# A change to a kernel

A Trainium2 kernel in Tile. Each change is traced through the code before it is run; then its result is given, and at the end why.

## The inputs

From the reference program:

~~~python
kernel_name = 'mk_decoder_postln_d1_seqx_r8_986c12'
~~~

The reference program's inputs, by name, type and shape:

~~~text
x: float32 [8, 128, 512]
ctx_4096: float32 [8, 128, 512]
mask_BxSxS2_ff0: float32 [8, 128, 128]
L0_attn_w_qkv: float32 [1536, 512]
L0_attn_b_qkv: float32 [1536]
L0_attn_w_out: float32 [512, 512]
L0_attn_b_out: float32 [512]
L0_xattn_wq: float32 [512, 4096]
L0_xattn_wk: float32 [512, 1024]
L0_xattn_wv: float32 [512, 1024]
L0_xattn_wo: float32 [4096, 512]
L0_ffn_gate_w: float32 [512, 8]
L0_ffn_up_w: float32 [512, 1024]
L0_ffn_down_w: float32 [1024, 512]
L0_ffn_fc1_w: float32 [512, 256]
L0_ffn_fc2_w: float32 [256, 512]
L0_ffn_expert_w: float32 [256, 256]
L0_ffn_ln_gamma: float32 [512]
L0_ffn_ln_beta: float32 [512]
~~~

## The kernel

This version passes the check below.

~~~python
from contextlib import ExitStack
import numpy as np
import concourse.bass as bass
import concourse.tile as tile
from concourse import mybir
from concourse._compat import with_exitstack
F32 = mybir.dt.float32
F32R = mybir.dt.float32r
BF16 = mybir.dt.bfloat16
AF = mybir.ActivationFunctionType
ALU = mybir.AluOpType
PSUM = bass.MemoryType.PSUM
DRAM = bass.MemoryType.DRAM
P = 128
B, S, D = 8, 128, 512
NT = B * S
KC = D // P
NH, HD = 32, 16
NG, GH = 8, 4
EPS = 1e-5
def bc(ap, axis, n):
    v = ap.unsqueeze(axis)
    shape = list(v.shape)
    shape[axis] = n
    return v.broadcast_to(shape)
@with_exitstack
def decoder_layer(ctx: ExitStack, tc: tile.TileContext, a, out):
    nc = tc.nc
    const = ctx.enter_context(tc.tile_pool(name="const", bufs=1))
    stage = ctx.enter_context(tc.tile_pool(name="stage", bufs=4))
    act = ctx.enter_context(tc.tile_pool(name="act", bufs=4))
    tok = ctx.enter_context(tc.tile_pool(name="tok", bufs=9))
    small = ctx.enter_context(tc.tile_pool(name="small", bufs=4))
    dram = ctx.enter_context(tc.tile_pool(name="scratch", bufs=1, space=DRAM))
    ps = ctx.enter_context(tc.tile_pool(name="ps", bufs=1, space=PSUM))
    nc.scalar.preload_act_table_set("natural_log_exp_and_others")
    eps = const.tile([P, 1], F32, name="eps")
    nc.vector.memset(eps, EPS)
    def col(name, src, n):
        t = const.tile([P, n], F32, name=name)
        nc.sync.dma_start(out=t, in_=src)
        return t
    def row(pool, name, src):
        t = pool.tile([P, D], F32, name=name)
        nc.sync.dma_start(out=t, in_=src.partition_broadcast(P))
        return t
    def f(t):
        return t.bitcast(F32)
    def split(src, hi, lo, lo_eng=None):
        nc.scalar.copy(hi, src)
        (lo_eng or nc.vector).tensor_tensor(lo, src, f(hi), ALU.subtract)
    def load_split(src, hi, lo, lo_eng=None, shape=None):
        shape = list(shape or src.shape)
        r = stage.tile([P, 512], F32, tag="raw", name="raw")
        n = 1
        for s in shape[1:]:
            n *= s
        v = r[:, :n]
        if len(shape) == 3:
            v = v.rearrange("p (a b) -> p a b", a=shape[1])
        nc.sync.dma_start(out=v, in_=src)
        split(v, hi, lo, lo_eng or nc.gpsimd)
    def mm3(po, pairs):
        n = len(pairs)
        for i, ((wh, wl), (xh, xl)) in enumerate(pairs):
            nc.tensor.matmul(po, wh, xh, start=i == 0, stop=False)
            nc.tensor.matmul(po, wh, xl, start=False, stop=False)
            nc.tensor.matmul(po, wl, xh, start=False, stop=i == n - 1)
    def psum(tag, bufs, n=512):
        return ps.tile([P, n], F32, tag=tag, bufs=bufs, name=f"ps_{tag}")
    def feature_major(src, pool, tag, bufs, halves, hf):
        hi = pool.tile([P, KC, 512], F32R, tag=tag, bufs=bufs, name="xT_h")
        lo = pool.tile([P, KC, 512], F32R, tag=tag, bufs=bufs, name="xT_l")
        for kc in range(KC):
            load_split(
                src[kc * P : (kc + 1) * P, hf * 512 : (hf + 1) * 512],
                hi[:, kc, :],
                lo[:, kc, :],
                nc.vector,
            )
        halves.append((hi, lo))
    def rstd_of(mv, name):
        v = mv[:, 1:2]
        r = small.tile([P, 1], F32, tag="rs0", name=f"{name}_r0")
        nc.scalar.activation(r, v, AF.Ln, bias=eps)
        nc.scalar.activation(r, r, AF.Exp, scale=-0.5)
        ve = small.tile([P, 1], F32, tag="rs1", name=f"{name}_ve")
        nc.vector.tensor_scalar(ve, v, EPS, -0.5, ALU.add, ALU.mult)
        t = small.tile([P, 1], F32, tag="rs2", name=f"{name}_t")
        nc.vector.tensor_scalar(t, r, r, ve, ALU.mult, ALU.mult)
        o = small.tile([P, 1], F32, tag="rs3", name=f"{name}_r")
        nc.vector.tensor_scalar(o, t, 1.5, r, ALU.add, ALU.mult)
        return o
    def moments(src, name):
        st = small.tile([P, 6], F32, tag="bst", name=f"{name}_st")
        nc.vector.bn_stats(st, src)
        mv = small.tile([P, 2], F32, tag="bmv", name=f"{name}_mv")
        nc.vector.bn_aggr(mv, st)
        return mv[:, 0:1], rstd_of(mv, name)
    def layernorm(dst, src, name):
        mean, r = moments(src, name)
        nc.vector.tensor_scalar(dst, src, mean, r, ALU.subtract, ALU.mult)
    def transpose4(src, tag, bufs):
        pt = psum(tag, bufs)
        for c in range(4):
            nc.tensor.transpose(pt[:, c * P : (c + 1) * P], src[:, c * P : (c + 1) * P], ident)
        return pt.rearrange("p (c n) -> p c n", c=4)
    def transpose_split(src, hi, lo, tag, bufs):
        split(transpose4(src, tag, bufs), hi, lo)
    zero = const.tile([P, 256], BF16, name="zero")
    nc.vector.memset(zero, 0.0)
    pz = psum("w", 1)
    for _ in range(14):
        nc.tensor.matmul(pz[:, 0:256], zero[:, 0:P], zero, start=True, stop=True)
    kscr = dram.tile([NG, 2, P, 512], F32, name="kscr")
    vscr = dram.tile([B, S, NG * P], F32, name="vscr")
    qscr = dram.tile([4, 2, 2, P, 512], F32, name="qscr")
    sscr = dram.tile([4, 2, 2, P, 512], F32, name="sscr")
    def rope(sw, pq, cos, sin, dst):
        nc.scalar.copy(sw[0:64, :], pq[64:128, :])
        nc.scalar.copy(sw[64:128, :], pq[0:64, :])
        v = lambda x: x.rearrange("p (b n) -> p b n", b=4)
        nc.vector.tensor_tensor(v(dst), v(pq), bc(cos, 1, 4), ALU.mult)
        nc.gpsimd.tensor_tensor(v(sw), v(sw), bc(sin, 1, 4), ALU.mult)
        nc.vector.tensor_tensor(dst, dst, sw, ALU.add)
    saw = tc.alloc_tile_pool(name="saw", bufs=1, side="right")
    ce = tc.alloc_tile_pool(name="ce", bufs=1)
    with tc.tile_pool(name="kv", bufs=1) as kv:
        cT, WK, WV = [], [], []
        def load_wk(g):
            wh = kv.tile([P, KC, P], F32R, tag="wk", bufs=16, name="wk_h")
            wl = kv.tile([P, KC, P], F32R, tag="wk", bufs=16, name="wk_l")
            load_split(a["wk"][:, g * P : (g + 1) * P].rearrange("(kc p) n -> p kc n", p=P), wh, wl, nc.vector)
            WK.append((wh, wl))
        def load_wv(c):
            wh = kv.tile([P, KC, 512], F32R, tag="wv", bufs=4, name="wv_h")
            wl = kv.tile([P, KC, 512], F32R, tag="wv", bufs=4, name="wv_l")
            for kc in range(KC):
                load_split(a["wv"][kc * P : (kc + 1) * P, c * 512 : (c + 1) * 512],
                           wh[:, kc, :], wl[:, kc, :], nc.vector)
            WV.append((wh, wl))
        def k_unit(hf, g):
            wh, wl = WK[g]
            pk = psum("a", 2)
            mm3(pk, [((wh[:, kc, :], wl[:, kc, :]), (cT[hf][0][:, kc, :], cT[hf][1][:, kc, :])) for kc in range(KC)])
            t = kv.tile([P, 512], F32, tag="rope_t", bufs=2, name="rope_t")
            rope(kv.tile([P, 512], F32, tag="rope_s", bufs=2, name="rope_s"), pk, cos_k, sin_k, t)
            nc.sync.dma_start(out=kscr[g, hf], in_=t)
        def v_unit(b, c):
            wh, wl = WV[c]
            xh, xl = cT[b // 4]
            sl = slice((b % 4) * P, (b % 4 + 1) * P)
            pv = psum("a", 2)
            mm3(pv, [((xh[:, kc, sl], xl[:, kc, sl]), (wh[:, kc, :], wl[:, kc, :])) for kc in range(KC)])
            vs = kv.tile([P, 512], F32, tag="vs", bufs=3, name="vs")
            nc.scalar.copy(vs, pv)
            nc.sync.dma_start(out=vscr[b, :, c * 512 : (c + 1) * 512], in_=vs)
        load_wk(0)
        feature_major(a["ctxT"], kv, "ctx", 4, cT, 0)
        load_wk(1)
        cos_k = col("cos_k", a["c_cos_k"], S)
        sin_k = col("sin_k", a["c_sin_k"], S)
        load_wv(0)
        for g in range(2, 5):
            load_wk(g)
        load_wv(1)
        for g in range(5, NG):
            load_wk(g)
        feature_major(a["ctxT"], kv, "ctx", 4, cT, 1)
        k_unit(0, 0)
        for g in range(1, NG):
            k_unit(0, g)
            v_unit((g - 1) % 4, (g - 1) // 4)
        k_unit(1, 0)
        v_unit(3, 1)
        for g in range(1, NG):
            k_unit(1, g)
            v_unit(4 + (g - 1) % 4, (g - 1) // 4)
        v_unit(7, 1)
    cos_q = col("cos_q", a["c_cos_q"], S)
    sin_q = col("sin_q", a["c_sin_q"], S)
    ident = col("ident", a["c_ident"], P)
    x1T = []
    x1 = []
    sd = tc.alloc_tile_pool(name="sd", bufs=1, side="right", reuse_waits="tile")
    sa = tc.alloc_tile_pool(name="sa", bufs=1, reuse_waits="tile")
    xT = []
    wv_h = saw.tile([P, KC, 512], F32R, tag="wbig", bufs=2, name="wv_h")
    wv_l = saw.tile([P, KC, 512], F32R, tag="wbig", bufs=2, name="wv_l")
    for kc in range(KC):
        load_split(a["wqkvT"][kc * P : (kc + 1) * P, 2 * D : 3 * D], wv_h[:, kc, :], wv_l[:, kc, :])
    feature_major(a["xT"], act, "act", 4, xT, 0)
    feature_major(a["xT"], act, "act", 4, xT, 1)
    bq = col("bqk", a["b_qkv"][0 : 2 * D].rearrange("(t p) -> p t", p=P), 8)
    bv = row(saw, "bv", a["b_qkv"][2 * D : 3 * D])
    bo = row(sd, "bo", a["b_out"])
    W = {}
    def load_wqk(t):
        W[t] = []
        for j in range(2):
            wh = saw.tile([P, KC, P], F32R, tag="wqk", bufs=4, name="wqk_h")
            wl = saw.tile([P, KC, P], F32R, tag="wqk", bufs=4, name="wqk_l")
            c0 = j * D + t * P
            load_split(a["wqkvT"][:, c0 : c0 + P].rearrange("(kc p) n -> p kc n", p=P), wh, wl)
            W[t].append((wh, wl))
    load_wqk(0)
    NK = 2
    kS = []
    for i in range(NK):
        t = sa.tile([96, 16, 2 * S], F32R, name=f"kS{i}")
        nc.gpsimd.memset(f(t), 0.0)
        kS.append(t)
    def qk_unit(t, hf, j):
        wh, wl = W[t][j]
        pq = psum("a", 2)
        mm3(pq, [((wh[:, kc, :], wl[:, kc, :]), (xT[hf][0][:, kc, :], xT[hf][1][:, kc, :])) for kc in range(KC)])
        h = sa.tile([P, 512], F32R, tag="qk", bufs=4, name="qk_h")
        l = sa.tile([P, 512], F32R, tag="qk", bufs=4, name="qk_l")
        bcol = bq[:, j * 4 + t : j * 4 + t + 1]
        nc.scalar.activation(h, pq, AF.Identity, bias=bcol)
        nc.vector.scalar_tensor_tensor(l, pq, bcol, f(h), ALU.add, ALU.subtract)
        for z, x in enumerate((h, l)):
            nc.sync.dma_start(out=(sscr if j else qscr)[t, hf, z], in_=f(x))
    for j in range(2):
        qk_unit(0, 0, j)
    VW = 32
    V = sa.tile([P, B, NH * 18 + VW - 18], F32, name="V")
    nc.gpsimd.memset(V, 1.0)
    for b in range(B):
        xh, xl = xT[b // 4]
        sl = slice((b % 4) * P, (b % 4 + 1) * P)
        pv = psum("a", 2)
        mm3(pv, [((xh[:, kc, sl], xl[:, kc, sl]), (wv_h[:, kc, :], wv_l[:, kc, :])) for kc in range(KC)])
        v3 = lambda x: x.rearrange("p (h d) -> p h d", h=NH)
        nc.vector.tensor_tensor(v3(V[:, b, 0 : NH * 18])[:, :, 0:16], v3(pv), v3(bv), ALU.add)
    for j in range(2):
        qk_unit(0, 1, j)
    O = [tok.tile([P, D], F32, tag="tok", name="O") for _ in range(B)]
    units = [(t, b) for t in range(4) for b in range(B)]
    AL, QS, KS, PR, PT, OT, OS = {}, {}, {}, {}, {}, {}, {}
    AO = psum("o", 1)
    def load_stack(k):
        t, hf = k // 2, k % 2
        if hf == 0:
            AL[t] = sa.tile([P, 8, S], F32, tag="alibi", bufs=2, name="alibi")
            nc.sync.dma_start(out=AL[t], in_=a["c_alibi"][:, t * 8 : (t + 1) * 8, :])
        qs = sa.tile([96, 4, 512], F32R, tag="qs", bufs=2, name="qs")
        for blk, z in enumerate((0, 0, 1)):
            nc.sync.dma_start(
                out=f(qs)[blk * 32 : blk * 32 + 32],
                in_=qscr[t, hf, z].rearrange("(r j) n -> r j n", j=4))
        QS[t, hf] = qs
        ks = kS[k % NK]
        for blk, z in enumerate((0, 1, 0)):
            for s in range(2):
                p0 = blk * 32 + s * 16
                nc.sync.dma_start(
                    out=f(ks)[p0 : p0 + 16, :, s * S : (s + 1) * S],
                    in_=sscr[t, hf, z, s * 64 : s * 64 + 64].rearrange("(d j) (b n) -> d (j b) n", j=4, b=4))
        KS[t, hf] = ks
    def sA(n):
        t, b = units[n]
        qs, ks, al = QS[t, b // 4], KS[t, b // 4], AL[t]
        nm = small.tile([P, 8], F32, tag="nm", name="nm")
        ns = sa.tile([P, 8, S], F32, tag="ns", bufs=2, name="ns")
        for jj in range(2):
            pS = psum("s", 2)
            for j in range(2):
                nc.tensor.matmul(
                    pS[:, j * 256 : j * 256 + 256], qs[:, jj * 2 + j, (b % 4) * S : (b % 4 + 1) * S],
                    ks[:, (jj * 2 + j) * 4 + b % 4, :], start=True, stop=True)
            for h4 in range(4):
                h = jj * 4 + h4
                nc.vector.tensor_tensor_reduce(
                    ns[:, h, :], pS[:, h4 * S : (h4 + 1) * S], al[:, h, :],
                    -0.25, 3.0e38, ALU.add, ALU.min, nm[:, h : h + 1])
            hs = slice(jj * 4, jj * 4 + 4)
            nc.gpsimd.tensor_tensor(ns[:, hs, :], ns[:, hs, :], bc(nm[:, hs], 2, S), ALU.subtract)
            nc.scalar.activation(ns[:, hs, :], ns[:, hs, :], AF.Exp, scale=-1.0)
        PR[n] = ns
    def sB(n):
        pT = sa.tile([P, 8, S], F32, tag="pT", bufs=2, name="pT")
        for j in range(2):
            sl = slice(j * 4, j * 4 + 4)
            nc.scalar.copy(pT[:, sl, :], transpose4(PR[n][:, sl, :].rearrange("p h n -> p (h n)"), "t", 2))
        PT[n] = pT
    def sC(n):
        t, b = units[n]
        pO = AO[:, 0:256]
        for z in range(2):
            for j in range(4):
                h = z * 4 + j
                c0 = (t * 8 + h) * 18
                nc.tensor.matmul(pO[32 * j : 32 * j + 32, z * S : z * S + S], V[:, b, c0 : c0 + VW], PT[n][:, h, :],
                                 start=True, stop=True)
        oS = sa.tile([P, 256], F32, tag="oS", bufs=2, name="oS")
        nc.scalar.copy(oS, pO)
        OS[n] = oS
    def sE(n):
        t, b = units[n]
        pT = AO[:, 256:512]
        for z in range(2):
            nc.tensor.transpose(pT[:, z * S : z * S + S], OS[n][:, z * S : z * S + S], ident)
        o3 = pT.rearrange("p (h d) -> p h d", d=32)
        rc = small.tile([P, 8], F32, tag="rc", name="rc")
        nc.vector.reciprocal(rc, o3[:, :, 16])
        nc.vector.tensor_tensor(
            O[b][:, t * P : (t + 1) * P].rearrange("p (h d) -> p h d", d=16), o3[:, :, 0:16], bc(rc, 2, 16), ALU.mult)
    WOUT = []
    def load_wout():
        wh = saw.tile([P, KC, 512], F32R, tag="wbig", bufs=2, name="wout_h")
        wl = saw.tile([P, KC, 512], F32R, tag="wbig", bufs=2, name="wout_l")
        for kc in range(KC):
            load_split(a["woutT"][kc * P : (kc + 1) * P, :], wh[:, kc, :], wl[:, kc, :])
        WOUT.extend((wh, wl))
    RES = {}
    def sD0(b):
        res = sd.tile([P, D], F32, tag="res", bufs=2, name="res")
        nc.sync.dma_start(out=res, in_=a["x"][b])
        nc.gpsimd.tensor_tensor(res, res, bo, ALU.add)
        RES[b] = res
    def sD1(b):
        if b % 4 == 0:
            x1T.append((act.tile([P, KC, 512], F32R, tag="act", bufs=4, name="x1T_h"),
                        act.tile([P, KC, 512], F32R, tag="act", bufs=4, name="x1T_l")))
        oh = sd.tile([P, KC, P], F32R, tag="oth", bufs=1, name="oT_h")
        ol = sd.tile([P, KC, P], F32R, tag="otl", bufs=1, name="oT_l")
        transpose_split(O[b], oh, ol, "w", 1)
        OT[b] = oh, ol
    def sD2(b):
        oh, ol = OT[b]
        wh, wl = WOUT
        res = RES[b]
        po = psum("a", 2)
        mm3(po, [((oh[:, kc, :], ol[:, kc, :]), (wh[:, kc, :], wl[:, kc, :])) for kc in range(KC)])
        nc.vector.tensor_tensor(res, po, res, ALU.add)
        xb = tok.tile([P, D], F32, tag="tok", name="x1")
        layernorm(xb, res, "ln1")
        x1.append(xb)
    def sD3(b):
        sl = slice((b % 4) * P, (b % 4 + 1) * P)
        transpose_split(x1[b], x1T[b // 4][0][:, :, sl], x1T[b // 4][1][:, :, sl], "w", 1)
    NU = len(units)
    for k in range(NK):
        load_stack(k)
    def drain(n):
        if 0 <= n - 30 < B:
            sD3(n - 30)
        if 0 <= n - 28 < B:
            sD2(n - 28)
        if 0 <= n - 27 < B:
            sD1(n - 27)
        if 0 <= n - 26 < B:
            sD0(n - 26)
    NUC = NG * B
    POOLS = {"ce": ce}
    KINDS = {
        "wq0": ("ce", 4), "wq1": ("ca", 4), "k": ("ca", 3), "v": ("ca", 6), "ns": ("ca", 3), "pt": ("ca", 4),
        "ot": ("ca", 4), "rope_s": ("ca", 2), "q": ("ca", 10), "wo0": ("ca", 8), "fy": ("ca", 4), "fz": ("ca", 2),
        "wo1": ("cb", 8), "fx": ("cb", 10),
    }
    def ct(kind, name, shape=(P, 512), dtype=F32R):
        pool, n = KINDS[kind]
        return POOLS[pool].tile(list(shape), dtype, tag=kind, bufs=n, name=name)
    WQ = {}
    flip = [0]
    def lo_engine():
        flip[0] += 1
        return nc.vector if flip[0] % 2 and flip[0] < 24 else nc.gpsimd
    def load_wq(g, h):
        kind = "wq0" if h < 2 else "wq1"
        wh, wl = ct(kind, "wq_h", (P, KC, P)), ct(kind, "wq_l", (P, KC, P))
        c0 = (g * GH + h) * P
        load_split(a["wq"][:, c0 : c0 + P].rearrange("(kc p) n -> p kc n", p=P), wh, wl, lo_engine())
        WQ[g, h] = wh, wl
    for n in range(-1, NU + 2):
        if 0 <= n < NU:
            sB(n)
        if n + 1 < NU:
            sA(n + 1)
            t, b = units[n + 1]
            if b == 0 and t < 3:
                load_wqk(t + 1)
            if b == 0 and t == 2:
                load_wout()
            k = t * 2 + b // 4 + NK
            if b % 4 == 3 and k < 8:
                load_stack(k)
        if 0 <= n - 1 < NU:
            sC(n - 1)
        if 0 <= n - 2 < NU:
            sE(n - 2)
        if 0 <= n < NU:
            t, b = units[n]
            if t < 3 and b < 4:
                qk_unit(t + 1, b // 2, b % 2)
        drain(n)
        if n in (20, 22):
            load_wq(0, (n - 20) // 2)
    sa.release()
    ca = tc.alloc_tile_pool(name="ca", bufs=1, reuse_waits="tile")
    POOLS["ca"] = ca
    WO, Q, KV = {}, {}, {}
    CP, CT, CO = {}, {}, {}
    def load_wo(g, h):
        kind = f"wo{g % 2}"
        wh, wl = ct(kind, "wo_h"), ct(kind, "wo_l")
        r0 = (g * GH + h) * P
        load_split(a["wo"][r0 : r0 + P, :], wh, wl, lo_engine())
        WO[g, h] = wh, wl
    def load_kv(u):
        g, hf = u // 2, u % 2
        k = ct("k", "k", (P, 512), F32)
        nc.sync.dma_start(out=k, in_=kscr[g, hf])
        vh = ct("v", "v_h", (P, 4, P), F32R)
        vl = ct("v", "v_l", (P, 4, P), F32R)
        load_split(vscr[hf * 4 : hf * 4 + 4, :, g * P : (g + 1) * P].rearrange("b k n -> k b n"), vh, vl)
        KV[u] = k, vh, vl
    def loads(k):
        if not 0 <= k < NUC:
            return
        u, h = k // 4, k % 4
        if u % 2 == 0:
            load_wq(u // 2, h)
            load_wo(u // 2, h)
        if h == 0:
            load_kv(u)
    def q_unit(k):
        if not 0 <= k < NUC:
            return
        u, h = k // 4, k % 4
        g, hf = u // 2, u % 2
        wh, wl = WQ[g, h]
        pq = psum("a", 2)
        mm3(pq, [((wh[:, kc, :], wl[:, kc, :]), (x1T[hf][0][:, kc, :], x1T[hf][1][:, kc, :])) for kc in range(KC)])
        Q[u, h] = ct("q", "q", dtype=F32)
        rope(ct("rope_s", "rope_s", dtype=F32), pq, cos_q, sin_q, Q[u, h])
    def cA(n):
        if not 0 <= n < NUC:
            return
        u, i = n // 4, n % 4
        b = (u % 2) * 4 + i
        k = KV[u][0]
        sl = slice(i * S, (i + 1) * S)
        mask = ca.tile([P, S], F32, tag="mask", bufs=2, name="mask")
        nc.sync.dma_start(out=mask, in_=a["mask"][b])
        nm = small.tile([P, GH], F32, tag="cnm", name="cnm")
        sm = small.tile([P, GH], F32, tag="csm", name="csm")
        ns = ct("ns", "ns", (P, GH, S), F32)
        pS = psum("s", 2)
        for h in range(GH):
            o = pS[:, h * S : (h + 1) * S]
            nc.tensor.matmul(o, Q[u, h][:, sl], k[:, sl], start=True, stop=True)
            nc.vector.tensor_tensor_reduce(
                ns[:, h, :], o, mask, -1.0, 3.0e38, ALU.add, ALU.min, nm[:, h : h + 1])
        for h in range(GH):
            nc.scalar.activation(ns[:, h, :], ns[:, h, :], AF.Exp, bias=nm[:, h : h + 1], scale=-1.0,
                                 accum_out=sm[:, h : h + 1])
        rc = small.tile([P, GH], F32, tag="crc", name="crc")
        nc.vector.reciprocal(rc, sm)
        nc.vector.tensor_tensor(ns, ns, bc(rc, 2, S), ALU.mult)
        CP[n] = ns
    def cB(n):
        if not 0 <= n < NUC:
            return
        pth = ct("pt", "pt_h", (P, GH, S), F32R)
        ptl = ct("pt", "pt_l", (P, GH, S), F32R)
        transpose_split(CP[n].rearrange("p h n -> p (h n)"), pth, ptl, "t", 2)
        CT[n] = pth, ptl
    def cC(n):
        if not 0 <= n < NUC:
            return
        u, i = n // 4, n % 4
        _, vh, vl = KV[u]
        pth, ptl = CT[n]
        pO = psum("o", 1)
        fl = lambda x: x.rearrange("p h n -> p (h n)")
        mm3(pO, [((vh[:, i, :], vl[:, i, :]), (fl(pth), fl(ptl)))])
        oh = ct("ot", "ot_h", (P, GH, S), F32R)
        ol = ct("ot", "ot_l", (P, GH, S), F32R)
        split(pO, fl(oh), fl(ol))
        CO[n] = oh, ol
    def cD(n):
        if not 0 <= n < NUC:
            return
        u, i = n // 4, n % 4
        b = (u % 2) * 4 + i
        oh, ol = CO[n]
        pw = psum("w", 1)
        mm3(pw, [((oh[:, h, :], ol[:, h, :]), WO[u // 2, h]) for h in range(GH)])
        nc.vector.tensor_tensor(x1[b], pw, x1[b], ALU.add)
    LA, LW = 6, 9
    def pair(kind, name, src, shape=(P, 512)):
        h, l = ct(kind, f"{name}_h", shape), ct(kind, f"{name}_l", shape)
        load_split(src, h, l)
        return h, l
    cols = lambda x, m: x[:, m * P : (m + 1) * P].rearrange("(kc p) n -> p kc n", p=P)
    F1, UP, DN, EF, EX, F2, AFF = [], [], [], [], [], [], []
    def ef_unit():
        eh, el = EX[0]
        for m in range(2):
            pe = psum("a", 2)
            sl = slice(m * P, (m + 1) * P)
            mm3(pe, [((eh[:, kc, sl], el[:, kc, sl]), F2[kc]) for kc in range(2)])
            h, l = ct("fx", "ef_h"), ct("fx", "ef_l")
            split(pe, h, l)
            EF.append((h, l))
    def up_load(m):
        UP.append(pair(("wq0", "wq1", "q", "q")[m // 2], "up", cols(a["up"], m), (P, KC, P)))
    def dn_load(k):
        DN.append(pair(f"wo{k // 4}", "dn", a["down"][k * P : (k + 1) * P, :]))
    def f1_load(m):
        rows = slice(m * 256, (m + 1) * 256)
        fh, fl = ct("fx", "f1_h", (P, 2, 272)), ct("fx", "f1_l", (P, 2, 256))
        load_split(a["fc1"][rows, :].rearrange("(kc p) n -> p kc n", p=P), fh[:, :, 0:256], fl)
        load_split(a["gate"][rows, :].rearrange("(kc p) n -> p kc n", p=P), fh[:, :, 256:264], fh[:, :, 264:272])
        F1.append((fh, fl))
    jobs = {
        42: [lambda: EX.append(pair("fx", "ex", a["expT"].rearrange("(kc p) n -> p kc n", p=P), (P, 2, 256)))],
        43: [lambda: F2.append(pair("fx", "f2", a["fc2"][0:P, :]))],
        44: [lambda: F2.append(pair("fx", "f2", a["fc2"][P : 2 * P, :]))],
        45: [ef_unit],
        47: [lambda: f1_load(0)],
        48: [lambda: f1_load(1)],
    }
    for m in range(4):
        jobs[51 + m] = [lambda m=m: up_load(m)]
        jobs[59 + m] = [lambda m=m: up_load(4 + m), lambda m=m: dn_load(m)]
    x2T = []
    def ln2(b):
        layernorm(x1[b], x1[b], "ln2")
        if b % 4 == 0:
            x2T.append((act.tile([P, KC, 512], F32R, tag="act", bufs=4, name="x2T_h"),
                        act.tile([P, KC, 512], F32R, tag="act", bufs=4, name="x2T_l")))
        sl = slice((b % 4) * P, (b % 4 + 1) * P)
        transpose_split(x1[b], x2T[b // 4][0][:, :, sl], x2T[b // 4][1][:, :, sl], "t", 2)
    load_wq(0, 2)
    load_kv(0)
    load_wq(0, 3)
    for n in range(NU + 2, NU + 7):
        drain(n)
        if n < NU + 6:
            q_unit(n - NU - 2)
    for h in range(2):
        load_wo(0, h)
    sd.release()
    saw.release()
    POOLS["cb"] = tc.alloc_tile_pool(name="cb", bufs=1, reuse_waits="tile")
    for h in range(2, 4):
        load_wo(0, h)
    for k in range(4, LW - 2):
        loads(k)
    for n in range(-2, NUC + 2):
        loads(n + LW)
        cA(n + 1)
        cB(n)
        cD(n - 1)
        cC(n)
        q_unit(n + LA)
        for job in jobs.get(n, []):
            job()
        if n - 2 >= NUC - 8:
            ln2(n - 2 - (NUC - 8))
    for k in range(4, 8):
        dn_load(k)
    gam = ct("fx", "gam", dtype=F32)
    nc.sync.dma_start(out=gam, in_=a["gamma"].partition_broadcast(P))
    bet = ct("fx", "bet", dtype=F32)
    nc.sync.dma_start(out=bet, in_=a["beta"].partition_broadcast(P))
    htags = ["v"] * 6 + ["pt"] * 4 + ["ot"] * 4 + ["k"] * 2
    def up_unit(hf, m):
        xh, xl = x2T[hf]
        wh, wl = UP[m]
        pu = psum("a", 2)
        mm3(pu, [((wh[:, kc, :], wl[:, kc, :]), (xh[:, kc, :], xl[:, kc, :])) for kc in range(KC)])
        r = ct("ns", "relu", (P, 512), F32)
        nc.scalar.activation(r, pu, AF.Relu)
        nc.gpsimd.tensor_tensor(r, r, r, ALU.mult)
        th, tl = htags[2 * m], htags[2 * m + 1]
        hh, hl = ct(th, "h_h"), ct(tl, "h_l")
        split(r, hh, hl)
        return hh, hl
    def lat_unit(hf, i, L):
        xh, xl = x2T[hf]
        sl = slice(i * P, (i + 1) * P)
        pl = psum("o", 1)
        for kc in range(KC):
            fh, fl = F1[kc // 2]
            j = kc % 2
            nc.tensor.matmul(pl[:, 0:272], xh[:, kc, sl], fh[:, j, :], start=kc == 0, stop=False)
            nc.tensor.matmul(pl[:, 0:264], xl[:, kc, sl], fh[:, j, 0:264], start=False, stop=False)
            nc.tensor.matmul(pl[:, 0:256], xh[:, kc, sl], fl[:, j, :], start=False, stop=kc == KC - 1)
        lg = small.tile([P, 8], F32, tag="lg", name="lg")
        nc.scalar.copy(lg, pl[:, 264:272])
        nc.vector.tensor_tensor(lg, pl[:, 256:264], lg, ALU.add)
        top = small.tile([P, 8], F32, tag="top", name="top")
        nc.vector.max(top, lg)
        rs = small.tile([P, 1], F32, tag="rsum", name="rsum")
        nc.vector.tensor_tensor(rs, top[:, 0:1], top[:, 1:2], ALU.add)
        lt = ct("fz", "lat", (P, 256), F32)
        nc.scalar.activation(lt, pl[:, 0:256], AF.Copy, scale=rs)
        pt = psum("t", 2)
        for kc in range(2):
            nc.tensor.transpose(pt[:, kc * P : (kc + 1) * P], lt[:, kc * P : (kc + 1) * P], ident)
        for kc in range(2):
            split(pt[:, kc * P : (kc + 1) * P], L[kc][0][:, sl], L[kc][1][:, sl])
    def out_unit(hf, i, H, L):
        b = hf * 4 + i
        sl = slice(i * P, (i + 1) * P)
        nc.gpsimd.tensor_tensor(x1[b], x1[b], bet, ALU.add)
        pd = psum("s", 2)
        mm3(pd, [((h[:, sl], l[:, sl]), w) for (h, l), w in zip(L + H, EF + DN)])
        mean, r = moments(pd, "ln3")
        z = ct("q", "z", dtype=F32)
        nc.vector.scalar_tensor_tensor(z, pd, mean, gam, ALU.subtract, ALU.mult)
        nc.vector.scalar_tensor_tensor(z, z, r, x1[b], ALU.mult, ALU.add)
        y = ct("rope_s", "y", (P, 512), F32)
        layernorm(y, z, "ln4")
        nc.sync.dma_start(out=out[b], in_=y)
    for hf in range(2):
        L = [(ct("fy", "lat_h"), ct("fy", "lat_l")) for _ in range(2)]
        for i in range(4):
            lat_unit(hf, i, L)
        H = [up_unit(hf, m) for m in range(8)]
        for i in range(4):
            out_unit(hf, i, H, L)
    for pool in (POOLS["cb"], ca, ce):
        pool.release()
def _consts():
    c = {}
    c["c_ident"] = np.eye(P, dtype=np.float32)
    inv = (np.float32(1.0) / np.float32(10000.0) ** (np.arange(0, P, 2, dtype=np.float32) / np.float32(P))).astype(np.float32)
    ang = np.arange(S, dtype=np.float32)[:, None] * inv[None, :]
    cos = np.concatenate([np.cos(ang), np.cos(ang)], -1).T.astype(np.float32)
    sin = np.concatenate([-np.sin(ang), np.sin(ang)], -1).T.astype(np.float32)
    sc = np.float32(1.0 / np.sqrt(np.float64(P)))
    c["c_cos_k"] = np.ascontiguousarray(cos)
    c["c_sin_k"] = np.ascontiguousarray(sin)
    c["c_cos_q"] = np.ascontiguousarray(cos * sc)
    c["c_sin_q"] = np.ascontiguousarray(sin * sc)
    m = np.arange(1, NH + 1, dtype=np.float32) * np.float32(8.0 / NH)
    slopes = (1.0 / np.power(2.0, m.astype(np.float64))).astype(np.float32)
    pos = np.arange(1 - S, 1, dtype=np.float32)
    al = (slopes[:, None] * pos[None, :]).astype(np.float32) * np.float32(4.0)
    causal = np.arange(S)[:, None] >= np.arange(S)[None, :]
    c["c_alibi"] = np.ascontiguousarray(
        np.where(causal[:, None, :], al[None, :, :], np.float32(-4.0e9)).astype(np.float32))
    return c
def kernel(x, ctx_4096, mask_BxSxS2_ff0, L0_attn_w_qkv, L0_attn_b_qkv, L0_attn_w_out, L0_attn_b_out,
           L0_xattn_wq, L0_xattn_wk, L0_xattn_wv, L0_xattn_wo, L0_ffn_gate_w, L0_ffn_up_w, L0_ffn_down_w,
           L0_ffn_fc1_w, L0_ffn_fc2_w, L0_ffn_expert_w, L0_ffn_ln_gamma, L0_ffn_ln_beta):
    import concourse.bacc as _bacc
    from concourse.bass_utils import run_bass_kernel_spmd as _run
    t = lambda v: np.ascontiguousarray(np.asarray(v).T)
    n = lambda v: np.ascontiguousarray(np.asarray(v))
    head = lambda r: r.reshape(4, 4, 2, HD).transpose(0, 2, 3, 1).reshape(-1)
    rows = np.arange(3 * D)
    order = np.concatenate([head(rows[:D]), head(rows[D : 2 * D]), rows[2 * D :]])
    arrays = {
        "x": n(x),
        "xT": t(np.asarray(x).reshape(NT, D)),
        "ctxT": t(np.asarray(ctx_4096).reshape(NT, D)),
        "mask": n(mask_BxSxS2_ff0),
        "wqkvT": t(np.asarray(L0_attn_w_qkv)[order]),
        "b_qkv": n(np.asarray(L0_attn_b_qkv)[order]),
        "woutT": t(L0_attn_w_out),
        "b_out": n(L0_attn_b_out),
        "wq": n(L0_xattn_wq),
        "wk": n(L0_xattn_wk),
        "wv": n(L0_xattn_wv),
        "wo": n(L0_xattn_wo),
        "gate": n(L0_ffn_gate_w),
        "up": n(L0_ffn_up_w),
        "down": n(L0_ffn_down_w),
        "fc1": n(L0_ffn_fc1_w),
        "fc2": n(L0_ffn_fc2_w),
        "expT": t(L0_ffn_expert_w),
        "gamma": n(L0_ffn_ln_gamma),
        "beta": n(L0_ffn_ln_beta),
    }
    arrays.update(_consts())
    nc = _bacc.Bacc("TRN2", target_bir_lowering=False, num_devices=1)
    feed, args = {}, {}
    for name, v in arrays.items():
        feed[f"in_{name}"] = v
        args[name] = nc.dram_tensor(f"in_{name}", v.shape, mybir.dt.from_np(v.dtype), kind="ExternalInput").ap()
    o = nc.dram_tensor("out_0", (B, S, D), F32, kind="ExternalOutput").ap()
    with tile.TileContext(nc, schedule_with_timeline_sim=True) as tc:
        decoder_layer(tc, args, o)
    r = _run(nc, [feed], core_ids=[0])
    return r.results[0]["out_0"]
~~~

## The check

Each version is built for the chip and then run in the instruction-level simulator with its race detector on. The run must end, and the outputs must be finite and agree with the reference within bounds. A version can fail by a data race, a semaphore race, a deadlock, NaN or inf, wrong values, a read of memory that it has not written, or a refusal by the build. The simulator fills memory that was never written with NaN and refuses most reads of bytes that still belong to an earlier tile. Tile gives a tile its slot at its first write; tiles of one tag take their slots in the order in which the code first writes them, while other ready work may be reordered; a deadlock over slots is found when the kernel is built. The race detector takes semaphore waits and drains, with what follows from them, as order. Queue order serves between TensorE's matmuls and transposes, except in the row-tile case below; on another engine it does not order a compute instruction's write after an earlier compute instruction's read, whatever the distance. It also counts as data races, when nothing orders them, two engines on one PSUM bank and 32-partition quadrant, reads included; two matmuls from different row tiles of one tiling mode into one bank and quadrant; and two Pool instructions in which different Q7 cores both read or both write the same 16 partitions, the cores being counted from each operand's start partition. A wait on an engine's compute instruction covers its earlier compute instructions. Most reads of SBUF or PSUM bytes last written under another tensor's name are refused, padding included.

## Change 1, to the kernel above

~~~diff
--- before.py
+++ after.py
@@ -226,7 +226,7 @@
     VW = 32
     V = sa.tile([P, B, NH * 18 + VW - 18], F32, name="V")
     nc.gpsimd.memset(V, 1.0)
-    for b in range(B):
+    def vs_unit(b):
         xh, xl = xT[b // 4]
         sl = slice((b % 4) * P, (b % 4 + 1) * P)
         pv = psum("a", 2)
@@ -235,15 +235,15 @@
         nc.vector.tensor_tensor(v3(V[:, b, 0 : NH * 18])[:, :, 0:16], v3(pv), v3(bv), ALU.add)
     for j in range(2):
         qk_unit(0, 1, j)
+    for b in range(4):
+        vs_unit(b)
     O = [tok.tile([P, D], F32, tag="tok", name="O") for _ in range(B)]
-    units = [(t, b) for t in range(4) for b in range(B)]
+    units = [(t, hf * 4 + i) for hf in range(2) for t in range(4) for i in range(4)]
     AL, QS, KS, PR, PT, OT, OS = {}, {}, {}, {}, {}, {}, {}
-    AO = psum("o", 1)
     def load_stack(k):
-        t, hf = k // 2, k % 2
-        if hf == 0:
-            AL[t] = sa.tile([P, 8, S], F32, tag="alibi", bufs=2, name="alibi")
-            nc.sync.dma_start(out=AL[t], in_=a["c_alibi"][:, t * 8 : (t + 1) * 8, :])
+        t, hf = k % 4, k // 4
+        AL[t, hf] = sa.tile([P, 8, S], F32, tag="alibi", bufs=2, name="alibi")
+        nc.sync.dma_start(out=AL[t, hf], in_=a["c_alibi"][:, t * 8 : (t + 1) * 8, :])
         qs = sa.tile([96, 4, 512], F32R, tag="qs", bufs=2, name="qs")
         for blk, z in enumerate((0, 0, 1)):
             nc.sync.dma_start(
@@ -260,7 +260,7 @@
         KS[t, hf] = ks
     def sA(n):
         t, b = units[n]
-        qs, ks, al = QS[t, b // 4], KS[t, b // 4], AL[t]
+        qs, ks, al = QS[t, b // 4], KS[t, b // 4], AL[t, b // 4]
         nm = small.tile([P, 8], F32, tag="nm", name="nm")
         ns = sa.tile([P, 8, S], F32, tag="ns", bufs=2, name="ns")
         for jj in range(2):
@@ -286,7 +286,7 @@
         PT[n] = pT
     def sC(n):
         t, b = units[n]
-        pO = AO[:, 0:256]
+        pO = psum("o", 1)[:, 0:256]
         for z in range(2):
             for j in range(4):
                 h = z * 4 + j
@@ -298,7 +298,7 @@
         OS[n] = oS
     def sE(n):
         t, b = units[n]
-        pT = AO[:, 256:512]
+        pT = psum("w", 1)[:, 0:256]
         for z in range(2):
             nc.tensor.transpose(pT[:, z * S : z * S + S], OS[n][:, z * S : z * S + S], ident)
         o3 = pT.rearrange("p (h d) -> p h d", d=32)
@@ -339,19 +339,13 @@
         x1.append(xb)
     def sD3(b):
         sl = slice((b % 4) * P, (b % 4 + 1) * P)
-        transpose_split(x1[b], x1T[b // 4][0][:, :, sl], x1T[b // 4][1][:, :, sl], "w", 1)
+        transpose_split(x1[b], x1T[b // 4][0][:, :, sl], x1T[b // 4][1][:, :, sl], "a", 2)
     NU = len(units)
-    for k in range(NK):
-        load_stack(k)
-    def drain(n):
-        if 0 <= n - 30 < B:
-            sD3(n - 30)
-        if 0 <= n - 28 < B:
-            sD2(n - 28)
-        if 0 <= n - 27 < B:
-            sD1(n - 27)
-        if 0 <= n - 26 < B:
-            sD0(n - 26)
+    load_stack(0)
+    def drain(n, d, lags=None):
+        for lag, step in lags or ((6, sD3), (3, sD2), (1, sD1), (0, sD0)):
+            if n - lag in d:
+                step(d[n - lag])
     NUC = NG * B
     POOLS = {"ce": ce}
     KINDS = {
@@ -373,30 +367,33 @@
         c0 = (g * GH + h) * P
         load_split(a["wq"][:, c0 : c0 + P].rearrange("(kc p) n -> p kc n", p=P), wh, wl, lo_engine())
         WQ[g, h] = wh, wl
+    D0 = {17 + 3 * b: b for b in range(4)}
     for n in range(-1, NU + 2):
+        if n + 1 < NU:
+            sA(n + 1)
         if 0 <= n < NU:
             sB(n)
         if n + 1 < NU:
-            sA(n + 1)
-            t, b = units[n + 1]
-            if b == 0 and t < 3:
-                load_wqk(t + 1)
-            if b == 0 and t == 2:
+            m, i = (n + 1) // 4, (n + 1) % 4
+            if i == 0 and m < 3:
+                load_wqk(m + 1)
+            if n + 1 == 17:
                 load_wout()
-            k = t * 2 + b // 4 + NK
-            if b % 4 == 3 and k < 8:
-                load_stack(k)
         if 0 <= n - 1 < NU:
             sC(n - 1)
         if 0 <= n - 2 < NU:
             sE(n - 2)
         if 0 <= n < NU:
-            t, b = units[n]
-            if t < 3 and b < 4:
-                qk_unit(t + 1, b // 2, b % 2)
-        drain(n)
-        if n in (20, 22):
-            load_wq(0, (n - 20) // 2)
+            m, i = n // 4, n % 4
+            if m < 3:
+                qk_unit(m + 1, i // 2, i % 2)
+            if m == 3:
+                vs_unit(4 + i)
+            if i == 1 and m < 7:
+                load_stack(m + 1)
+        drain(n, D0)
+        if n in (28, 30):
+            load_wq(0, (n - 28) // 2)
     sa.release()
     ca = tc.alloc_tile_pool(name="ca", bufs=1, reuse_waits="tile")
     POOLS["ca"] = ca
@@ -489,7 +486,7 @@
         pw = psum("w", 1)
         mm3(pw, [((oh[:, h, :], ol[:, h, :]), WO[u // 2, h]) for h in range(GH)])
         nc.vector.tensor_tensor(x1[b], pw, x1[b], ALU.add)
-    LA, LW = 6, 9
+    LA, LW = 6, 8
     def pair(kind, name, src, shape=(P, 512)):
         h, l = ct(kind, f"{name}_h", shape), ct(kind, f"{name}_l", shape)
         load_split(src, h, l)
@@ -537,10 +534,12 @@
     load_wq(0, 2)
     load_kv(0)
     load_wq(0, 3)
-    for n in range(NU + 2, NU + 7):
-        drain(n)
-        if n < NU + 6:
-            q_unit(n - NU - 2)
+    D1 = {b: 4 + b for b in range(4)}
+    for n in range(10):
+        drain(NU + 2 + n, D0)
+        drain(n, D1, ((6, sD3), (3, sD2), (1, sD1), (0, sD0)))
+        if 0 <= n - 0 < 4:
+            q_unit(n - 0)
     for h in range(2):
         load_wo(0, h)
     sd.release()
~~~

### Trace

1. The hunks in order.
- The V projection loop becomes `vs_unit(b)` (PSUM tag "a", `wbig`, `xT`, `V[:, b]`). Trips 0..3 run after `qk_unit(0, 1, j)`.
- `units` becomes half-major: index = 16*hf + 4*t + i. `AO` disappears.
- `load_stack(k)` uses t = k % 4, hf = k // 4, with one `alibi` tile per call. `sA` reads `AL[t, b // 4]`.
- `sC` takes a fresh "o" tile, `sE` a fresh "w" tile, and `sD3` uses "a".
- `drain` is driven by a dictionary. `D0` = {17:0, 20:1, 23:2, 26:3}.
- The main loop puts `sA(n+1)` before `sB(n)` and moves the loads, `qk_unit`, `vs_unit(4 + i)` and `load_wq`.
- `LW` goes from 9 to 8.
- The tail loop runs ten trips with `D1` = {0:4, 1:5, 2:6, 3:7} and four `q_unit`s.

2. Does scratch data exist before each stack load? `load_stack(0)` reads t=0, hf=0, stored by `qk_unit(0, 0, j)` earlier. In the loop, `load_stack(m + 1)` runs at n = 4m+1. Take m=0: trip 0 issues `qk_unit(1, 0, 0)`, and trip 1 issues `qk_unit(1, 0, 1)` just before `load_stack(1)`, so t=1, hf=0 is complete. Take m=3, n=13: `load_stack(4)` is t=0, hf=1, stored before the loop. Take m=6, n=25: `load_stack(7)` is t=3, hf=1, stored at n=10 and 11. First use of stack m+1 is `sA(4m+4)` at n = 4m+3, two trips later. Closed.

3. Are two buffers enough for `kS`, `qs` and `alibi`? Stack m+1 replaces stack m-1, whose last reader `sA(4m-1)` is issued at n = 4m-2, before the write at 4m+1. `kS` zeros outside the diagonal stay, since each stack writes the same positions. Closed.

4. V. `vs_unit(4..7)` run at n=12..15; the first reader, `sC(16)`, is at n=17. The last head's window is 31*18+32 = 590 columns, the tile's width, and the memset covers the tail. `wv_h` and `wv_l` are last read at n=15; `load_wout` writes the `wbig` slots at n=16. `xT[1]` is also last read at n=15, and `xT[0]` at n=9. The first `x1T[0]` write is `sD3(0)` at n=23. All ordered forward.

5. PSUM. Tags are a 2, s 2, t 2, o 1, w 1: eight banks. The "o" tile in `sC` is fully written, since four 32-partition column tiles times two 128-column slices cover [128, 256] before `nc.scalar.copy(oS, pO)`. The Trainium skill lets different column tiles share a bank, and each matmul here stands alone, so a `start` that clears bits loses no sum. In `sE`, two transposes write 256 columns before `reciprocal` reads column 16 of each head. Separate tiles mean `sC` and `sE` no longer share a bank.

6. Rotation in the attention loop. `ns(n+1)` takes the slot of `ns(n-1)`, read by `sB(n-1)` one trip before. `pT(n)` replaces `pT(n-2)`, whose `sC` ran at trip n-1. `oS(n-1)` replaces `oS(n-3)`, whose `sE` was at n-1. Swapping `sA` and `sB` leaves these forward.

7. The `tok` tag has nine slots. First writes: `O[0..3]` at n=2..5, `O[4]`, `O[5]`, `O[6]` at n=18, 19, 20, then `x1[0]` in `sD2(0)` at n=20 after `sE`, then `O[7]` at 21: nine tiles. `x1[1]` at n=23 needs `O[0]`, last read in `sD1(0)` at n=18. `x1[2]` at 26 needs `O[1]`, read at 21. `x1[4]` needs `O[3]`, read at 27. Is `O[b]` complete when read? b=0 ends with unit 12, `sE` at n=14; b=3 with unit 15 at n=17; b=7 with unit 31 at n=33, before the tail. Yes.

8. Does `load_wqk` collide with its predecessor? At n=3, `load_wqk(2)` comes before `qk_unit(1, 1, 1)` in the same trip, and `wqk` has four slots. The j=1 tiles of W[2] must therefore wait for a reader later in the code. Is there a cycle? `qk_unit(1, 1, 1)` needs W[1], `xT`, a tile of "a" and two of `qk`; none waits on W[2]. The blocked split holds a `raw` slot that `qk_unit` does not want. Ready work may be taken ahead, so no cycle arises.

9. The tail shows the same inversion more strongly. With lags 1 and 3 and spacing 1, `sD1(5)` is at trip 2 and `sD2(4)` at trip 3, while `oth` and `otl` have one slot each. `sD1(5)` fills the "w" bank and its copies wait for `sD2(4)`. Likewise `sD0(6)` at trip 2 waits for `res` of batch 4. What does `sD2(4)` need? A tile of "a", WOUT, `OT[4]`, `RES[4]`, a `tok` slot and `small` slots. Code order on "a" is `q_unit(0)`, `(1)`, `(2)`, `sD2(4)`; those q units read `x1T[0]`, complete after `sD3(3)` at n=32, and WQ loaded before the loop. Neither "w" nor `oth` is wanted by `sD2(4)`, and `sD3` now uses "a" too. After it, `sD1(5)` proceeds, `sD2(5)` at trip 4 follows, and so on. `OT[b]` and `RES[b]` are per-batch names, so data is not mixed. No cycle.

10. Does the tail finish? `sD2(7)` is at trip 6 and `sD3(7)` at trip 9, the last of `range(10)`. `D0` ended at n=32 in the main loop, and the tail's D0 call matches nothing. `x1` is appended in order 0..7. `x1T[1]` is created in `sD1(4)` and filled before `q_unit(4)`.

11. `LW` = 8: `range(4, 6)` loads 4 and 5, and n=-2 loads 6, so nothing is skipped. `q_unit(n + 6)` stays behind `loads(n + 8)`. `load_wq(7, 3)` (k=59) now falls at n=51, before that trip's `up_load(0)`. `load_kv(15)` moves to n=52, after `up_load(0)` took one `raw` slot. That upload waits on WQ[7,0] until `q_unit(60)` at n=54, but three other `raw` slots remain, and `load_kv(15)` comes before `up_load(1)`. Its v slots belong to KV[12], last read by `cC(51)` at n=51. The `wq0` wait on a later reader existed with LW = 9 too, at the same n=51 and 54. No cycle.

12. Space does not grow: pools, tags and buffer counts in SBUF are unchanged. No operand moves to an engine that cannot reach it.

13. Weighing: the riskiest access is the single-slot `oth` write of `sD1(5)` ahead of `sD2(4)`. It closes because `sD2(4)` takes `psum("a", 2)` and nothing queued behind the blocked copy. The forecast is that the build finds a schedule and the values agree.

Verdict before the run: it passes the check (chance of passing: 84 in 100).

### Result

The version passed the check.

## Why change 1 passed

A near version read memory that it had not written, or went out of bounds:

~~~text
RuntimeError: Attempt to read data for sbuf tensor x1T_h_2627 (id: 332) accessed memory that's potentially conflicting with
  - xT_l_856 (line 73, id: 116)
~~~

From that version to this one:

~~~diff
--- before.py
+++ after.py
@@ -344,5 +344,5 @@
     load_stack(0)
     def drain(n, d, lags=None):
-        for lag, step in lags or ((4, sD3), (2, sD2), (1, sD1), (0, sD0)):
+        for lag, step in lags or ((6, sD3), (3, sD2), (1, sD1), (0, sD0)):
             if n - lag in d:
                 step(d[n - lag])
@@ -368,5 +368,5 @@
         load_split(a["wq"][:, c0 : c0 + P].rearrange("(kc p) n -> p kc n", p=P), wh, wl, lo_engine())
         WQ[g, h] = wh, wl
-    D0 = {21 + 3 * b: b for b in range(4)}
+    D0 = {17 + 3 * b: b for b in range(4)}
     for n in range(-1, NU + 2):
         if n + 1 < NU:
@@ -378,5 +378,5 @@
             if i == 0 and m < 3:
                 load_wqk(m + 1)
-            if n + 1 == 14:
+            if n + 1 == 17:
                 load_wout()
         if 0 <= n - 1 < NU:
@@ -536,6 +536,7 @@
     load_wq(0, 3)
     D1 = {b: 4 + b for b in range(4)}
-    for n in range(9):
-        drain(n, D1, ((5, sD3), (3, sD2), (1, sD1), (0, sD0)))
+    for n in range(10):
+        drain(NU + 2 + n, D0)
+        drain(n, D1, ((6, sD3), (3, sD2), (1, sD1), (0, sD0)))
         if 0 <= n - 0 < 4:
             q_unit(n - 0)
~~~

The easiest place to break was coverage: every batch's `sD3` must actually be called before `q_unit` reads that batch's half of `x1T`. `drain` runs a step only when `n - lag in d`, so a trip past the loop's end is dropped silently.

The main loop, `range(-1, NU + 2)`, ends at n=33. Here `D0 = {17 + 3 * b: b for b in range(4)}` puts batch 3 at 26, and with lag 6 `sD3(3)` runs at n=32. All four token blocks of `x1T[0]` are then written before `q_unit(0)`.

The near version had 21 + 3*b and lag 4. Batch 3 started at 30, `sD2(3)` with lag 2 still ran at 32, but `sD3(3)` fell on 34. Its tail drained only `D1`, so that step never ran and columns 384 to 511 of `x1T[0]` stayed unwritten. `q_unit(0)` reads all 512 columns, and the `act` slot still held `xT` bytes. The message names exactly `x1T_h` over `xT_l`; that the reader is `q_unit(0)` is likely, not named.

The rule is the check's refusal of bytes last written under another tensor's name. The added `drain(NU + 2 + n, D0)` matches nothing here (34 - 6 = 28, above 26), so the earlier start decides. With the near version's numbers, that call alone would have run `sD3(3)` in tail trip 0, ahead of `q_unit(0)` (not run).

On a chip. No chip run of this version is shown, and a pass in the simulator leaves that open.

The trace in hindsight. The forecast was right. Step 10 decided it, with step 9's count: `sD3(3)` at n=32, inside a loop that ends at 33, and "the tail's D0 call matches nothing". Recounted, both hold. Step 13 ranked the `oth` inversion as riskiest, while the near run broke on a missing `sD3` call. The result settles the doubts of steps 8, 9 and 11: the build found no slot deadlock in the `wqk`, `oth`, `res` or `wq0` waits.

To carry over. When steps fire only on `n - lag in d`, add the largest key to the largest lag and compare it with the last trip of every loop that calls `drain` with that dictionary. A step beyond it is dropped and leaves its part of the tile unwritten.
